# A change to a kernel

A Trainium2 kernel in raw Bass. Each change is traced through the code before it is run; then its result is given, and at the end why.

## The inputs

From the reference program:

~~~python
kernel_name = 'mk_xattn_ffn_d1_seqx_r4_062af2'
~~~

The reference program's inputs, by name, type and shape:

~~~text
x: float32 [2, 1024, 256]
ctx_1024: float32 [2, 77, 256]
mask_1x1xSxS2_ik0: int32 [1, 1, 1024, 77]
L0_xattn_Wq: float32 [256, 256]
L0_xattn_bq: float32 [256]
L0_xattn_Wk: float32 [256, 256]
L0_xattn_bk: float32 [256]
L0_xattn_Wv: float32 [256, 256]
L0_xattn_bv: float32 [256]
L0_xattn_Wo: float32 [256, 256]
L0_xattn_bo: float32 [256]
L0_ffn_w_router: float32 [256, 8]
L0_ffn_w1: float32 [8, 256, 1024]
L0_ffn_b1: float32 [8, 1024]
L0_ffn_w2: float32 [8, 1024, 256]
L0_ffn_b2: float32 [8, 256]
~~~

## The kernel

This version passes the check below. Parts that the changes do not touch are left out, as marked.

~~~python
from contextlib import ExitStack
import concourse.bass as bass
from concourse import mybir
ALU = mybir.AluOpType
ACT = mybir.ActivationFunctionType
AX = mybir.AxisListType
F32 = mybir.dt.float32
F32R = mybir.dt.float32r
F16 = mybir.dt.float16
BF16 = mybir.dt.bfloat16
I32 = mybir.dt.int32
U32 = mybir.dt.uint32
P = 128
NEG = -1.0e30
# ... lines 15 to 34 left out
def xattn_moe_kernel(nc, x, ctx_in, mask, Wq, bq, Wk, bk, Wv, bv, Wo, bo, w_router, w1, b1, w2, b2, out):
    NB, SQ, D = x.shape
    NK = ctx_in.shape[1]
    NE, _, HID = w1.shape
    NH = 16
    DH = D // NH
    KT = D // P
    MT = HID // P
    NTOK = NB * SQ
    NT = NTOK // P
    TPB = SQ // P
    G = 2
    GT = G * P
    NM = NT // G
# ... lines 49 to 54 left out
    KV = NK + 1
    NP = NH // 2
    SR = 3 * DH
    SK = 2 * SR
    MROW = 96
    VW = 3 * DH + 1
    VS = 64
# ... lines 62 to 68 stand in the diff
    mask_v = mask.rearrange("a b (t p) k -> p (a b t) k", p=P)
    TOK, GATE, XW = D, D + 1, D + 2
    xe = nc.dram_tensor("expert_in", (SLOTS, XW), F32, kind="Internal").ap()
    xe_v = xe.rearrange("(c t p) d -> p c t d", t=G, p=P)
    qscr = nc.dram_tensor("q_by_head", (QB, D, 3, GT), F32, kind="Internal").ap()
    kscr = nc.dram_tensor("k_by_head", (D, 3, NB * NK), F32, kind="Internal").ap()
    with ExitStack() as es:
        def sb_in(stack, name, shape, dt=F32):
            return stack.enter_context(nc.sbuf_tensor(name, shape, dt))
        def sb(name, shape, dt=F32):
            return sb_in(es, name, shape, dt)
        def sem(name):
            return es.enter_context(nc.semaphore(name))
        identf = sb("identf", [P, P])
        identb = sb("identb", [P, P], BF16)
        before = sb("before", [P, P], BF16)
# ... lines 85 to 88 left out
        tokid = sb("tokid", [P, NT, 2])
# ... lines 90 to 102 left out
        wvT = ft("wvT", [P, KT, D])
# ... lines 104 to 106 left out
        bv_b = ft("bv_b", [KV, D])
        bo3 = ft("bo3", [3, D])
        bo_p = ft("bo_p", [3, 4, D])
        vf = ft("vf", [KV, NB * D])
        vrest = ft("vrest", [KV, 2, NB * D])
# ... lines 112 to 119 left out
        def at_(name, shape, dt=F32):
            return sb_in(ea, name, shape, dt)
        wqT = at_("wqT", [P, KT, D])
        woT = at_("woT", [P, KT, D])
        cT = at_("cT", [P, KT, NB, KV])
        bo_h = at_("bo_h", [3, 3, D], BF16)
        bscale = at_("bscale", [P, 1])
        vcat = at_("vcat", [KV, NB, NH, VW], BF16)
        mraw = at_("mraw", [P, TPB, NK], I32)
        mb = at_("mb", [P, TPB, KV], BF16)
        mmx = at_("mmx", [P, TPB * P], BF16)
# ... lines 131 to 141 stand in the diff
        xn = at_("xn", [P, G, D])
        xT = at_("xT", [P, KT, GT])
        qh = at_("qh", [P, KT, GT], F32R)
        ql = at_("ql", [P, KT, GT], F32R)
        nm = at_("nm", [P, G, NH])
        mhl = at_("mhl", [P, G, 2 * NH], BF16)
        osum = at_("osum", [P, NH, DH])
        rinv = at_("rinv", [P, NH])
        o = at_("o", [P, G, D])
# ... lines 151 to 156 left out
        rows = at_("rows", [P, 2, G, 2, XW])
# ... lines 158 to 175 left out
        gt = at_("gt", [P, 2, G, 2])
# ... lines 177 to 188 left out
        ps = es.enter_context(nc.psum_tensor("ps", [P, 8, 512], F32))
        SC, ST, PV, XA, XB = 0, 2, 4, 6, 7
# ... lines 191 to 195 left out
        S = {n: sem(n) for n in (
            "const_ready", "const_step", "sel_ready", "zrow_ready", "kst_clear",
            "x_loaded0", "x_loaded1", "x_loaded2", "wq_loaded", "wk_loaded", "wv_loaded", "wo_loaded", "c_loaded",
            "bv_loaded", "bo_loaded", "wr_loaded", "b2_loaded", "bias_loaded", "mask_loaded",
            "wq_turned", "wk_turned", "wv_turned", "wo_turned", "c_turned", "bias_turned", "mask_turned",
            "wq_copied", "wk_copied", "wv_copied", "wo_copied", "c_copied", "bias_copied", "mask_copied",
# ... lines 202 to 215 left out
        def vpart(i):
            return vcat[:, :, :, i * DH:(i + 1) * DH]
        def vview(t_):
            return t_.rearrange("p (b h d) -> p b h d", b=NB, h=NH)
        def wait_apart(eng):
            eng.nop(nofuse=True)
        def toks(m):
            return slice(m * G, (m + 1) * G)
        @block.sync
        def _(sp):
# ... lines 226 to 229 left out
            sp.dma_start(bv_b[:], bv.rearrange("(a d) -> a d", a=1).partition_broadcast(KV)).then_inc(S["bv_loaded"], 16)
            sp.dma_start(wnat[:, 3], Wo.rearrange("(r p) d -> p r d", p=P)).then_inc(S["wo_loaded"], 16)
            sp.dma_start(bo3[:], bo.rearrange("(a d) -> a d", a=1).partition_broadcast(3)).then_inc(S["bo_loaded"], 16)
# ... lines 233 to 243 left out
            def load_q(m):
                slot = m % QB
                sp.wait_ge(S["q_stored"], 48 * (m + 1))
                if m >= QB:
                    sp.wait_ge(S["b_ready"], NG * (m - QB + 1))
# ... lines 249 to 316 left out
        def _(pool):
# ... lines 318 to 323 left out
            g.affine_select(out=identf[:], in_=identf[:], compare_op=ALU.not_equal, fill=1.0, base=0,
                            pattern=[[-1, P]], channel_multiplier=1).then_inc(S["const_ready"], 1)
            g.affine_select(out=identb[:], in_=identb[:], compare_op=ALU.not_equal, fill=1.0, base=0,
                            pattern=[[-1, P]], channel_multiplier=1).then_inc(S["const_ready"], 1)
            g.affine_select(out=bscale[:], in_=bscale[:], compare_op=ALU.not_equal, fill=float(NK), base=-NK,
                            pattern=[[0, 1]], channel_multiplier=1).then_inc(S["const_ready"], 1)
            def inverse_std(m_, r_, tag, done, n, per):
                pool.wait_ge(S[tag], 2 * G * (n + 1))
                g.tensor_scalar(r_[:], m_[:, :, 1], EPS, None, ALU.add).then_inc(S[done], 1)
                pool.wait_ge(S[done], per * n + 1)
                g.tensor_tensor(r_[:], r_[:], mhalf[:], ALU.pow).then_inc(S[done], 1)
            def norm1(m):
                inverse_std(mv, rstd, "stat_step", "rstd_ready", m, 2)
                if m < 3:
                    return
                pool.wait_ge(S["rstd_ready"], 2 * (m + 1))
                pool.wait_ge(S["xT_ready"], m)
                g.tensor_tensor(xn[:], xs[:, toks(m), :], mv[:, :, 0:1].to_broadcast([P, G, D]),
                                ALU.subtract).then_inc(S["xn_ready"], 1)
                pool.wait_ge(S["xn_ready"], 2 * m + 1)
                g.tensor_tensor(xn[:], xn[:], rstd[:].unsqueeze(2).to_broadcast([P, G, D]),
                                ALU.mult).then_inc(S["xn_ready"], 1)
# ... lines 346 to 352 left out
            g.affine_select(out=ek_sel[:], in_=ek_sel[:], compare_op=ALU.not_equal, fill=1.0, base=0,
                            pattern=[[0, NH], [-1, KV]], channel_multiplier=1).then_inc(S["sel_ready"], 1)
            for part in range(2):
                pool.wait_ge(S["sel_ready"], 2 + part)
                g.affine_select(out=ek_sel[:], in_=ek_sel[:], compare_op=ALU.not_equal, fill=1.0, base=-(MROW + part * NH),
                                pattern=[[-1, NH], [0, KV]], channel_multiplier=1).then_inc(S["sel_ready"], 1)
            pool.wait_ge(S["const_ready"], 3)
            g.tensor_copy(vcat[:, :, :, 3 * DH:VW], bscale[0:KV].unsqueeze(1).unsqueeze(1).to_broadcast([KV, NB, NH, 1])
# ... lines 361 to 367 stand in the diff
            g.memset(zrow[:, GATE:GATE + 1], 0.0).then_inc(S["zrow_ready"], 1)
            g.memset(before[:], 1.0)
# ... lines 370 to 374 left out
            g.iota(tokid[:], pattern=[[P, NT], [0, 2]], base=0, channel_multiplier=1,
                   allow_small_or_imprecise_dtypes=True).then_inc(S["const_step"], 1)
            pool.wait_ge(S["const_step"], 2)
            g.affine_select(out=before[:], in_=before[:], compare_op=ALU.is_gt, fill=0.0, base=0,
                            pattern=[[1, P]], channel_multiplier=-1).then_inc(S["const_step"], 1)
# ... lines 380 to 386 stand in the diff
                inverse_std(mv2, rstd2, "stat2_step", "rstd2_step", n, 4)
                g.tensor_scalar(nmean2[:], mv2[:, :, 0], -1.0, None, ALU.mult).then_inc(S["rstd2_step"], 1)
                pool.wait_ge(S["rstd2_step"], 4 * n + 3)
                g.tensor_tensor(nbias2[:], nmean2[:], rstd2[:], ALU.mult).then_inc(S["rstd2_step"], 1)
            def running(n):
                pool.wait_ge(S["oh_ready"], 2 * (n + 1))
                if n > 0:
                    pool.wait_ge(S["pos_ready"], n)
                g.tensor_tensor(run[:, 0, :], run[:, 1, :], ohs[:, 1, :], ALU.add).then_inc(S["run_step"], 1)
                pool.wait_ge(S["run_step"], 3 * n + 1)
                g.tensor_tensor(ohs[:], oh[:, n % 2, :, 0, :], oh[:, n % 2, :, 1, :], ALU.add).then_inc(S["run_step"], 1)
                pool.wait_ge(S["run_step"], 3 * n + 2)
                g.tensor_tensor(run[:, 1, :], run[:, 0, :], ohs[:, 0, :], ALU.add).then_inc(S["run_ready"], 1)
# ... lines 400 to 405 stand in the diff
                    g.tensor_tensor(pick[:, t], oh[:, n % 2, t], slotv[:, t, :].unsqueeze(1).to_broadcast([P, 2, NE]),
                                    ALU.mult).then_inc(S["pick_ready"], 1)
            def dispatch(n):
                base = n * 4
                pool.wait_ge(S["sk_ready"], n + 1)
                pool.wait_ge(S["run_step"], 3 * (n + 1))
# ... lines 412 to 422 stand in the diff
                g.tensor_copy(sidx[:, n % 2], kp[:]).then_inc(S["route_step"], 1)
                pool.wait_ge(S["route_step"], base + 4)
                pool.wait_ge(S["xn2_ready"], 2 * (n + 1))
                wait_apart(pool)
                for t in range(G):
                    for k in range(2):
                        g.indirect_dma_start(xe, bass.IndirectOffsetOnAxis(ap=sidx[:, n % 2, t, k:k + 1], axis=0),
                                             rows[:, n % 2, t, k, :], None, bounds_check=SLOTS - 1,
# ... lines 431 to 450 stand in the diff
                pool.wait_ge(S["xc_loaded%d" % par], at((half + 1) * 16))
                if later(c, 1):
                    scattered(par, half)
                wait_apart(pool)
                g.tensor_copy(ctok[:, par, :], xc[:, par, :, TOK])
                g.tensor_copy(cgate[:, par, :], xc[:, par, :, GATE]).then_inc(S["tags_ready"], 1)
            def scattered(par, n):
# ... lines 458 to 473 left out
            pool.wait_ge(S["x1_stored"], 16 * (NM // 2))
# ... lines 475 to 500 left out
        def _(act):
# ... lines 502 to 507 left out
            act.dma_start(mraw[:], mask_v).then_inc(S["mask_loaded"], 16)
# ... lines 509 to 511 left out
            a.activation(wkT[:].rearrange("p k d -> p (k d)"), ps[:, 1, :], ACT.Copy).then_inc(S["wk_copied"], 1)
            act.wait_ge(S["c_turned"], 1)
            a.activation(cT[:, :, :, 0:NK], ps[:, 2, 0:KT * NB * NK].rearrange("p (k b c) -> p k b c", k=KT, b=NB),
                         ACT.Copy).then_inc(S["c_copied"], 1)
            act.wait_ge(S["wq_turned"], 1)
            a.activation(wqT[:].rearrange("p k d -> p (k d)"), ps[:, 0, :], ACT.Copy).then_inc(S["wq_copied"], 1)
            act.wait_ge(S["bias_turned"], 1)
            a.activation(bcol[:], ps[:, 4, 0:NE * MT + 2 * KT], ACT.Copy).then_inc(S["bias_copied"], 1)
            xz = xe[0:SLOTS, :].rearrange("(p r) d -> p (r d)", p=P)
            def clear_rows(i):
                act.wait_ge(S["zrow_ready"], 1)
                act.dma_start(xz[:, i * 8 * XW:(i + 1) * 8 * XW].rearrange("p (r d) -> p r d", d=XW),
                              zrow[:].unsqueeze(1).to_broadcast([P, 8, XW])).then_inc(S["zero_done"], 16)
            def copy_xT(m):
                act.wait_ge(S["xT_ready"], m + 1)
                if m > 0:
                    act.wait_ge(S["q_ready"], m)
                a.activation(xT[:].rearrange("p k t -> p (k t)"), ps[:, XA, :], ACT.Copy).then_inc(S["xT_copied"], 1)
            def head_q(m):
                act.wait_ge(S["q_ready"], m + 1)
                if m > 0:
                    act.wait_ge(S["q_stored"], 48 * m)
                for r in range(KT):
                    ins = a.activation(qh[:, r, :], bank(XB, KT)[:, r, :], ACT.Identity, bias=bcol[:, nb1 + r:nb1 + r + 1])
                ins.then_inc(S["q_head"], 1)
            def exps(m, q):
                u = NG * m + q
                act.wait_ge(S["b_ready"], u + 1)
# ... lines 540 to 550 stand in the diff
            def copy_oT(m):
                act.wait_ge(S["oT_ready"], m + 1)
                if m > 0:
                    act.wait_ge(S["wo_ready"], m)
                a.activation(oT[:].rearrange("p k t -> p (k t)"), ps[:, XA, :], ACT.Copy).then_inc(S["oT_copied"], 1)
            def normal2(n):
                act.wait_ge(S["rstd2_step"], 4 * (n + 1))
                if n >= 2:
                    act.wait_ge(S["scattered%d" % (n % 2)], n // 2 * (2 * G * 16))
# ... lines 560 to 562 left out
            def copy_x2T(n):
# ... lines 564 to 566 left out
                a.activation(x2T[:].rearrange("p k t -> p (k t)"), ps[:, XA, :], ACT.Copy).then_inc(S["x2T_copied"], 1)
            def copy_mT(m):
                act.wait_ge(S["mT_ready"], m + 1)
                cs = slice((m % MPB) * GT, (m % MPB + 1) * GT)
                a.activation(mmx[MROW:MROW + 2 * NH, cs], bank16(SC)[MROW:MROW + 2 * NH, 0:GT], ACT.Copy).then_inc(S["mT_copied"], 1)
            def gate_exp(n):
                act.wait_ge(S["gd_ready"], n + 1)
                a.activation(ge[:], gd[:], ACT.Exp).then_inc(S["ge_ready"], 1)
            def head(e, par, half):
# ... lines 576 to 582 left out
                a.activation(wh[par][:, hs], wraw[:, hs], ACT.Copy).then_inc(S["w_head"], 1)
            copy_xT(0)
            head_q(0)
            act.wait_ge(S["wv_turned"], 1)
            a.activation(wvT[:].rearrange("p k d -> p (k d)"), ps[:, 5, :], ACT.Copy).then_inc(S["wv_copied"], 1)
            copy_xT(1)
# ... lines 589 to 622 stand in the diff
                    head(0, 0, i - 4)
                if n >= 0:
# ... lines 625 to 630 stand in the diff
                if 1 <= i <= 2:
                    clear_rows(3 * (i - 1) + 2)
                if i < NM:
                    exps(i, 6)
                if 0 <= w < NM:
# ... lines 636 to 641 stand in the diff
                    gate_exp(n)
            def ffn_xT(c, par):
                act.wait_ge(S["fxT_ready"], at(c + 1))
                a.activation(xTh[:, par, :], ps[:, 6, :], ACT.Copy).then_inc(S["fxT_head"], 1)
            def ffn_h(e, c, par):
                for i in range(MT // 2):
# ... lines 648 to 658 left out
                    a.activation(hh[:, par, 2 * i * CH:2 * (i + 1) * CH], hf[:, i % 2, :],
                                 ACT.Copy).then_inc(S["h_head"], 1)
# ... lines 661 to 679 left out
        def _(dve):
            v = nc.vector
            nb1 = NE * MT
            def stats(src, s_, m_, tag, n):
                for t in range(G):
                    v.bn_stats(s_[:, t, :], src(t)).then_inc(S[tag], 1)
# ... lines 686 to 688 left out
            def stats1(m):
                if m <= 2:
                    dve.wait_ge(S["x_loaded%d" % m], 16)
                if m > 0:
                    dve.wait_ge(S["xn_ready"], 2 * m)
                stats(lambda t: xs[:, m * G + t, :], st, mv, "stat_step", m)
            def normal1(m):
                dve.wait_ge(S["rstd_ready"], 2 * (m + 1))
                if m > 0:
                    dve.wait_ge(S["xT_ready"], m)
                for t in range(G):
                    v.tensor_scalar(xn[:, t, :], xs[:, m * G + t, :], mv[:, t, 0:1], rstd[:, t:t + 1],
                                    ALU.subtract, ALU.mult).then_inc(S["xn_ready"], 1)
            def rest_q(m):
                dve.wait_ge(S["q_head"], m + 1)
                if m > 0:
                    dve.wait_ge(S["q_stored"], 48 * m)
                for r in range(KT):
                    ins = v.scalar_tensor_tensor(out=ql[:, r, :], in0=bank(XB, KT)[:, r, :],
                                                 scalar=bcol[:, nb1 + r:nb1 + r + 1], in1=qh[:, r, :].bitcast(F32),
                                                 op0=ALU.add, op1=ALU.subtract)
                ins.then_inc(S["q_rest"], 1)
            def maximum(m, p, bank_no=SC):
                dve.wait_ge(S["a_ready"], PAIRS * m + p + 1)
                if m > 0 and p == 0:
                    dve.wait_ge(S["mhl_step"], 2 * m)
                v.tensor_reduce(nm[:, :, 4 * p:4 * p + 4],
                                ps[:, bank_no:bank_no + 2, 0:4 * KV].rearrange("p t (h k) -> p t h k", k=KV), AX.X,
                                ALU.max, negate=True).then_inc(S["max_ready"], 1)
            def split_max(m):
                dve.wait_ge(S["max_ready"], PAIRS * (m + 1))
                if m > 0:
                    dve.wait_ge(S["mT_ready"], m)
                v.tensor_copy(mhl[:, :, 0:NH], nm[:]).then_inc(S["mhl_step"], 1)
# ... lines 723 to 729 stand in the diff
                                ALU.subtract).then_inc(S["lo_ready"], 1)
            def sum_o(m, t):
# ... lines 732 to 735 left out
                pv = ps[:, PV:PV + 2, :].rearrange("p b c -> p (b c)").rearrange("p (h c) -> p h c", h=NH)
                v.tensor_reduce(osum[:], pv[:, :, 0:3 * DH].rearrange("p h (s d) -> p h d s", s=3), AX.X,
                                ALU.add).then_inc(S["norm_step"], 1)
                v.reciprocal(rinv[:], pv[:, :, 3 * DH]).then_inc(S["norm_step"], 1)
            def divide_o(m, t):
# ... lines 741 to 744 left out
                v.tensor_tensor(o[:, t, :].rearrange("p (h d) -> p h d", h=NH), osum[:],
                                rinv[:].unsqueeze(2).to_broadcast([P, NH, DH]), ALU.mult).then_inc(S["o_done"], 1)
            def residual(n):
                dve.wait_ge(S["wo_ready"], n + 1)
                v.tensor_tensor(xs[:, toks(n), :], bank(XB, G), xs[:, toks(n), :], ALU.add).then_inc(S["x1_ready"], 1)
# ... lines 750 to 754 left out
            def slot_values(n):
                dve.wait_ge(S["pos_ready"], n + 1)
                if n > 0:
                    dve.wait_ge(S["pick_ready"], 2 * n)
                v.tensor_tensor(slotv[:], ps[:, SC + 1, PO_AT:PO_AT + G * NE].rearrange("p (t e) -> p t e", t=G),
                                base_e[:].unsqueeze(1).to_broadcast([P, G, NE]), ALU.add).then_inc(S["slot_ready"], 1)
            def picked(n):
                dve.wait_ge(S["pick_ready"], 2 * (n + 1))
                if n > 0:
                    dve.wait_ge(S["route_step"], 4 * n)
                v.tensor_reduce(sk[:], pick[:], AX.X, ALU.add).then_inc(S["sk_ready"], 1)
            def route(n):
                dve.wait_ge(S["lg_ready"], n + 1)
                v.tensor_copy(lg[:], ps[:, SC + 1, LG_AT:LG_AT + G * NE].rearrange("p (t e) -> p t e", t=G)).then_inc(S["lg_copied"], 1)
# ... lines 769 to 783 left out
                for t in range(G):
                    v.tensor_tensor(oh[:, n % 2, t], ek[:, t, :].unsqueeze(2).to_broadcast([P, 2, NE]),
                                    iota_e[:].unsqueeze(1).to_broadcast([P, 2, NE]),
                                    ALU.is_equal).then_inc(S["oh_ready"], 1)
            def gates(n):
                dve.wait_ge(S["ge_ready"], n + 1)
                v.tensor_scalar(g1[:], ge[:], 1.0, None, ALU.add).then_inc(S["gate_step"], 1)
# ... lines 791 to 793 left out
                v.reciprocal(gt[:, n % 2, :, 0], g1[:]).then_inc(S["gate_step"], 1)
                dve.wait_ge(S["gate_step"], 2 * n + 2)
                v.tensor_tensor(gt[:, n % 2, :, 1], ge[:], gt[:, n % 2, :, 0], ALU.mult).then_inc(S["gates_ready"], 1)
# ... lines 797 to 801 left out
            def v_rest(i):
                dve.wait_ge(S["vpart_step"], 2 * i + 2)
                whole = vview(vrest[:, 0, :]) if i else vview(vf[:])
# ... lines 805 to 814 stand in the diff
                ins = v.tensor_scalar(ktf[:, r, :].rearrange("p (b k) -> p b k", b=NB),
                                      ps[:, 3, r * NB * KV:(r + 1) * NB * KV].rearrange("p (b k) -> p b k", b=NB)[:, :, 0:NK],
                                      bcol[:, nb1 + KT + r:nb1 + KT + r + 1], DH ** -0.5, ALU.add, ALU.mult)
            ins.then_inc(S["k_step"], 1)
            dve.wait_ge(S["k_step"], 1)
# ... lines 820 to 832 stand in the diff
            normal1(2)
# ... lines 834 to 854 stand in the diff
                v.tensor_copy(bo_h[:, 1, :], bo_p[:, 0, :]).then_inc(S["bo_step"], 1)
                dve.wait_ge(S["bo_step"], 3)
                v.tensor_tensor(bo_p[:, 1, :], bo_p[:, 0, :], bo_h[:, 1, :], ALU.subtract).then_inc(S["bo_step"], 1)
                v.tensor_scalar(bo_p[:, 2, :], bo_h[:, 0, :], identf[0:3, 0:1], None, ALU.mult).then_inc(S["bo_step"], 1)
                dve.wait_ge(S["bo_step"], 5)
                v.scalar_tensor_tensor(out=bo_p[:, 3, :], in0=bo_h[:, 1, :], scalar=identf[0:3, 1:2], in1=bo_p[:, 2, :],
                                       op0=ALU.mult, op1=ALU.add).then_inc(S["bo_step"], 1)
                dve.wait_ge(S["bo_step"], 6)
                v.scalar_tensor_tensor(out=bo_h[:, 2, :], in0=bo_p[:, 1, :], scalar=identf[0:3, 2:3], in1=bo_p[:, 3, :],
# ... lines 864 to 917 stand in the diff
            slot_values(NM - 1)
            picked(NM - 1)
            def ffn_xT(c, par):
                dve.wait_ge(S["fxT_head"], at(c + 1))
                v.tensor_tensor(xTl[:, par, :], ps[:, 6, :], xTh[:, par, :].bitcast(F32),
# ... lines 923 to 929 left out
            def ffn_y(e, c, par, half):
# ... lines 931 to 933 left out
                v.tensor_tensor(yb[:, par], ps[:, 4 + par, :].rearrange("p (t d) -> p t d", t=G),
                                b2_b[:, at(e), :].unsqueeze(1).to_broadcast([P, G, D]), ALU.add).then_inc(S["y_copied"], 1)
# ... lines 936 to 963 left out
        def _(pe):
            T = nc.tensor
# ... lines 966 to 969 left out
            def turn_weight(w, b, done):
                for k in range(KT):
                    for r in range(KT):
                        ins = T.transpose(ps[:, b, k * D + r * P:k * D + (r + 1) * P],
                                          wnat[:, w, r, k * P:(k + 1) * P], identf[:])
                ins.then_inc(S[done], 1)
# ... lines 976 to 981 left out
            def turn_xn(m):
                pe.wait_ge(S["xn_ready"], 2 * (m + 1))
                if m > 0:
                    pe.wait_ge(S["xT_copied"], m)
                if m >= 4:
                    pe.wait_ge(S["oT_copied"], m - 3)
                turn_macro(lambda t: xn[:, t, :], "xT_ready")
            def project_q(m):
                pe.wait_ge(S["xT_copied"], m + 1)
                if m > 0:
                    pe.wait_ge(S["q_rest"], m)
                if m >= 4:
                    pe.wait_ge(S["x1_ready"], m - 3)
                for r in range(KT):
                    for k in range(KT):
                        ins = T.matmul(bank(XB, KT)[:, r, :], wqT[:, k, r * P:(r + 1) * P], xT[:, k, :],
                                       start=(k == 0), stop=(k == KT - 1))
                ins.then_inc(S["q_ready"], 1)
            def scores(m, p, bank_no=SC, before_=1):
                b = m // MPB
                if p == 0:
                    pe.wait_ge(S["qs_loaded%d" % (m % QB)], 16 * (m // QB + 1))
                    if m > 0:
# ... lines 1005 to 1012 stand in the diff
                    dst = ps[:, bank_no + t, 0:4 * KV]
                    ts = slice(t * P, (t + 1) * P)
                    T.matmul(dst, identb[:], mb[:, (m % MPB) * G + t, :].unsqueeze(1).to_broadcast([P, 4, KV]),
                             start=True, stop=False)
                    for j in range(2):
                        pr = 2 * p + j
                        ins = T.matmul(ps[:, bank_no + t, j * 2 * KV:(j + 1) * 2 * KV], qs[:, m % QB, pr, ts],
                                       kst[:, b, 2 * pr:2 * pr + 2, :].rearrange("p h k -> p (h k)"),
                                       start=False, stop=(j == 1))
                ins.then_inc(S["a_ready"], 1)
# ... lines 1023 to 1027 left out
            def scores_t(m, q):
# ... lines 1029 to 1031 left out
                if u >= 2:
                    pe.wait_ge(S["exp_done"], u - 1)
                cs = slice((m % MPB) * GT, (m % MPB + 1) * GT)
                for s in range(2):
                    dst = ps[0:KV, ST + q % 2, s * GT:(s + 1) * GT]
# ... lines 1037 to 1039 left out
            def times_v(m, t):
                k = 2 * m + t
                if t == 0:
                    pe.wait_ge(S["exp_done"], NG * (m + 1))
                    pe.wait_ge(S["lo_ready"], NS * (m + 1))
                if k > 0:
                    pe.wait_ge(S["norm_step"], 2 * k)
                b = m // MPB
# ... lines 1048 to 1057 stand in the diff
            def turn_o(m):
                pe.wait_ge(S["o_done"], 2 * (m + 1))
                pe.wait_ge(S["xT_copied"], min(m + 4, NM))
# ... lines 1061 to 1063 left out
            def project_o(m):
                pe.wait_ge(S["oT_copied"], m + 1)
                pe.wait_ge(S["q_rest"], min(m + 4, NM))
                if m > 0:
                    pe.wait_ge(S["x1_ready"], m)
                for t in range(G):
                    ts = slice(t * P, (t + 1) * P)
                    dst = bank(XB, G)[:, t, :]
                    T.matmul(dst, onesb[0:3, :], bo_h[:, 2, :], start=True, stop=False)
                    for k in range(KT):
                        ins = T.matmul(dst, oT[:, k, ts], woT[:, k, :], start=False, stop=(k == KT - 1))
                ins.then_inc(S["wo_ready"], 1)
            def turn_x2(n):
                pe.wait_ge(S["xn2_ready"], 2 * (n + 1))
                pe.wait_ge(S["oT_copied"], n + 1)
                pe.wait_ge(S["xT_copied"], min(n + 5, NM))
                turn_macro(lambda t: rows[:, n % 2, t, 0, :], "x2T_ready")
            def logits(n):
# ... lines 1082 to 1088 stand in the diff
                        ins = T.matmul(ps[:, SC + 1, LG_AT + t * NE:LG_AT + (t + 1) * NE],
                                       x2T[:, k, t * P:(t + 1) * P], wr[:, k, :],
                                       start=(k == 0), stop=(k == KT - 1))
                ins.then_inc(S["lg_ready"], 1)
# ... lines 1093 to 1100 stand in the diff
                    ins = T.matmul(dst, onesb[:], run[:, t, :], start=False, stop=True)
                ins.then_inc(S["pos_ready"], 1)
            pe.wait_ge(S["const_ready"], 1)
            pe.wait_ge(S["wk_loaded"], 16)
            turn_weight(1, 1, "wk_turned")
            pe.wait_ge(S["c_loaded"], 16)
            for k in range(KT):
                for b in range(NB):
                    ins = T.transpose(ps[:, 2, (k * NB + b) * NK:(k * NB + b + 1) * NK],
                                      cnat[:, b, k * P:(k + 1) * P], identf[0:NK, 0:NK])
            ins.then_inc(S["c_turned"], 1)
            pe.wait_ge(S["wq_loaded"], 16)
            turn_weight(0, 0, "wq_turned")
# ... lines 1114 to 1119 stand in the diff
                for k in range(KT):
# ... lines 1121 to 1129 stand in the diff
            pe.wait_ge(S["mask_ready"], 1)
            pe.wait_ge(S["const_ready"], 2)
            for t in range(TPB):
# ... lines 1133 to 1163 stand in the diff
                    pe.wait_ge(S["v32_step"], 2 + NB)
                    pe.wait_ge(S["v_split"], 1)
# ... lines 1166 to 1171 stand in the diff
                    project_q(f)
                if nxt:
                    scores(i + 1, 0)
                if units:
                    scores_t(i, 2)
                if nxt:
                    scores(i + 1, 1)
                if units:
# ... lines 1180 to 1192 left out
                if units:
                    scores_t(i, 6)
                if tail:
                    turn_o(w)
                if nxt:
                    turn_max(i + 1)
                if i == 0:
                    pe.wait_ge(S["wr_loaded"], 16)
                    pe.wait_ge(S["bo_ready"], 1)
# ... lines 1202 to 1216 stand in the diff
                    pe.wait_ge(S["fxT_rest"], at(c))
                for k in range(KT):
                    for t in range(G):
                        ins = T.transpose(ps[:, 6, k * CH + t * P:k * CH + (t + 1) * P],
# ... lines 1221 to 1283 left out
~~~

## The check

Each version is built for the chip and then run in the instruction-level simulator with its race detector on. The run must end, and the outputs must be finite and agree with the reference within bounds. A version can fail by a data race, a semaphore race, a deadlock, NaN or inf, wrong values, a read of memory that it has not written, or a refusal by the build. The simulator fills memory that was never written with NaN and refuses most reads of bytes that still belong to an earlier tile. The race detector takes semaphore waits and drains, with what follows from them, as order. Queue order serves between TensorE's matmuls and transposes, except in the row-tile case below; on another engine it does not order a compute instruction's write after an earlier compute instruction's read, whatever the distance. It also counts as data races, when nothing orders them, two engines on one PSUM bank and 32-partition quadrant, reads included; two matmuls from different row tiles of one tiling mode into one bank and quadrant; and two Pool instructions in which different Q7 cores both read or both write the same 16 partitions, the cores being counted from each operand's start partition. A wait on an engine's compute instruction covers its earlier compute instructions. Most reads of SBUF or PSUM bytes last written under another tensor's name are refused, padding included.

## Change 1, to the kernel above

~~~diff
--- before.py
+++ after.py
@@ -62,7 +62,9 @@
     NG = NH // 2
     PAIRS = 4
     QB = 3
-    NS = NG // 2
+    SPLIT = (0, 1, 2, 4, 5, 6)
+    PLAIN = (3, 7)
+    NS, NF = len(SPLIT), len(PLAIN)
     x_v = x.rearrange("b (t p) d -> p (b t) d", p=P)
     out_v = out.rearrange("b (t p) d -> p (b t) d", p=P)
     out_rows = out.rearrange("b s d -> (b s) d")
@@ -131,11 +133,11 @@
         ek_sel = at_("ek_sel", [P, NH, KV], BF16)
         kst = at_("kst", [SK, NB, NH, KV], F32R)
         qs = at_("qs", [SK, QB, NP, GT], F32R)
-        v32 = at_("v32", [KV, NB, NS, 2, VW])
+        v32 = at_("v32", [KV, NB, NF, 2, VW])
         phi = at_("phi", [KV, 2, NS, 2 * GT], F16)
         plo = at_("plo", [KV, 2, NS, 2 * GT], F16)
         pf = at_("pf", [KV, 2, 2 * GT])
-        pn = at_("pn", [KV, 2, NS, 2 * GT])
+        pn = at_("pn", [KV, 2, NF, 2 * GT])
         st = at_("st", [P, G, 6])
         mv = at_("mv", [P, G, 2])
         rstd = at_("rstd", [P, G])
@@ -361,7 +363,7 @@
                           ).then_inc(S["vpart_step"], 1)
             g.memset(v32[:], 0.0).then_inc(S["v32_step"], 1)
             pool.wait_ge(S["v32_step"], 1)
-            g.tensor_copy(v32[:, :, :, :, 3 * DH:VW], bscale[0:KV].unsqueeze(1).unsqueeze(1).to_broadcast([KV, NB, 2 * NS, 1])
+            g.tensor_copy(v32[:, :, :, :, 3 * DH:VW], bscale[0:KV].unsqueeze(1).unsqueeze(1).to_broadcast([KV, NB, 2 * NF, 1])
                           .rearrange("p b (j s) a -> p b j s a", s=2)).then_inc(S["v32_step"], 1)
             g.memset(zrow[:, 0:TOK], 0.0)
             g.memset(zrow[:, TOK:TOK + 1], float(NTOK))
@@ -380,7 +382,7 @@
             pool.wait_ge(S["vf_ready"], 1)
             for b in range(NB):
                 g.tensor_copy(v32[:, b, :, :, 0:DH],
-                              vf[:, b * D:(b + 1) * D].rearrange("p (j s d) -> p j s d", s=4, d=DH)[:, :, 2:4, :]
+                              vf[:, b * D:(b + 1) * D].rearrange("p (j s d) -> p j s d", s=NH // NF, d=DH)[:, :, NH // NF - 2:, :]
                               ).then_inc(S["v32_step"], 1)
             g.memset(acc[:], 0.0).then_inc(S["acc_clear"], 1)
             def norm2(n):
@@ -400,6 +402,12 @@
                 if n >= 2:
                     pool.wait_ge(S["route_step"], 4 * (n - 1))
                 g.tensor_scalar(eb[:, n % 2], ek[:], float(CAP), None, ALU.mult).then_inc(S["run_step"], 1)
+            def tag_rows(n):
+                pool.wait_ge(S["gates_ready"], n + 1)
+                if n >= 2:
+                    pool.wait_ge(S["scattered%d" % (n % 2)], n // 2 * (2 * G * 16))
+                g.tensor_copy(rows[:, n % 2, :, :, TOK], tokid[:, toks(n), :])
+                g.tensor_copy(rows[:, n % 2, :, :, GATE], gt[:, n % 2])
             def picks(n):
                 pool.wait_ge(S["slot_ready"], n + 1)
                 for t in range(G):
@@ -412,11 +420,6 @@
                 g.tensor_tensor(pos[:], sk[:], eb[:, n % 2], ALU.subtract).then_inc(S["route_step"], 1)
                 pool.wait_ge(S["route_step"], base + 1)
                 g.tensor_scalar(kp[:], pos[:], float(CAP), float(SLOTS), ALU.is_ge, ALU.mult).then_inc(S["route_step"], 1)
-                pool.wait_ge(S["gates_ready"], n + 1)
-                if n >= 2:
-                    pool.wait_ge(S["scattered%d" % (n % 2)], n // 2 * (2 * G * 16))
-                g.tensor_copy(rows[:, n % 2, :, :, TOK], tokid[:, toks(n), :])
-                g.tensor_copy(rows[:, n % 2, :, :, GATE], gt[:, n % 2])
                 pool.wait_ge(S["route_step"], base + 2)
                 g.tensor_tensor(kp[:], kp[:], sk[:], ALU.add).then_inc(S["route_step"], 1)
                 pool.wait_ge(S["route_step"], base + 3)
@@ -431,20 +434,21 @@
                                              oob_is_err=False).then_inc(S["scattered%d" % (n % 2)], 16)
             for i in range(NM + 2):
                 n = i - 2
+                if n >= 1:
+                    tag_rows(n - 1)
                 if n >= 0:
                     norm2(n)
-                if i + 3 < NM:
-                    norm1(i + 3)
-                if n >= 0 and i < NM:
-                    running(n)
                 if n >= 1:
                     picks(n - 1)
                 if n == 1:
                     pool.wait_ge(S["zero_done"], 16 * (SLOTS // P // 8))
                 if n >= 1:
                     dispatch(n - 1)
-                if n >= 0 and i >= NM:
+                if i + 3 < NM:
+                    norm1(i + 3)
+                if n >= 0:
                     running(n)
+            tag_rows(NM - 1)
             picks(NM - 1)
             dispatch(NM - 1)
             def tags(c, par, half):
@@ -540,11 +544,12 @@
                 if m >= 2 and q == 0:
                     act.wait_ge(S["pv_ready"], 2 * (m - 1))
                 src = ps[0:KV, ST + q % 2, :]
-                if q % 2:
-                    a.activation(pn[:, m % 2, q // 2, :], src, ACT.Exp).then_inc(S["exp_done"], 1)
+                if q in PLAIN:
+                    a.activation(pn[:, m % 2, PLAIN.index(q), :], src, ACT.Exp).then_inc(S["exp_done"], 1)
                     return
-                v_ = NS * m + q // 2
-                a.activation(phi[:, m % 2, q // 2, :], src, ACT.Exp)
+                j = SPLIT.index(q)
+                v_ = NS * m + j
+                a.activation(phi[:, m % 2, j, :], src, ACT.Exp)
                 if v_ >= 2:
                     act.wait_ge(S["lo_ready"], v_ - 1)
                 a.activation(pf[:, v_ % 2, :], src, ACT.Exp).then_inc(S["exp_done"], 1)
@@ -589,34 +594,26 @@
             act.wait_ge(S["mask_turned"], 1)
             a.activation(mmx[0:KV, :], bank16(2)[0:KV, :], ACT.Copy).then_inc(S["mask_copied"], 1)
             head_q(1)
-            act.wait_ge(S["wo_turned"], 1)
-            a.activation(woT[:].rearrange("p k d -> p (k d)"), ps[:, 5, :], ACT.Copy).then_inc(S["wo_copied"], 1)
-            copy_xT(2)
-            head_q(2)
-            act.wait_ge(S["vf_ready"], 1)
-            a.activation(vpart(0), vview(vf[:]), ACT.Copy).then_inc(S["vpart_step"], 1)
             copy_mT(0)
             for i in range(NM + 2):
                 f, w, n = i + 2, i - 1, i - 2
                 if i < NM:
                     exps(i, 0)
-                if i == 0:
-                    act.wait_ge(S["vpart_step"], 3)
-                    a.activation(vpart(1), vview(vrest[:, 0, :]), ACT.Copy).then_inc(S["vpart_step"], 1)
                 if 1 <= i <= 2:
                     clear_rows(3 * (i - 1))
-                if 3 <= f < NM:
+                if f < NM:
                     copy_xT(f)
                 if i < NM:
                     exps(i, 1)
+                if i == 0:
+                    act.wait_ge(S["vf_ready"], 1)
+                    a.activation(vpart(0), vview(vf[:]), ACT.Copy).then_inc(S["vpart_step"], 1)
+                if i < NM:
                     exps(i, 2)
-                if 3 <= f < NM:
+                if f < NM:
                     head_q(f)
                 if i < NM:
                     exps(i, 3)
-                if i == 0:
-                    act.wait_ge(S["vpart_step"], 5)
-                    a.activation(vpart(2), vview(vrest[:, 1, :]), ACT.Copy).then_inc(S["v_split"], 1)
                 if 1 <= i <= 2:
                     clear_rows(3 * (i - 1) + 1)
                 if 4 <= i <= 5:
@@ -625,6 +622,12 @@
                     normal2(n)
                 if i < NM:
                     exps(i, 4)
+                if i == 0:
+                    act.wait_ge(S["wo_turned"], 1)
+                    a.activation(woT[:].rearrange("p k d -> p (k d)"), ps[:, 5, :], ACT.Copy).then_inc(S["wo_copied"], 1)
+                    act.wait_ge(S["vpart_step"], 3)
+                    a.activation(vpart(1), vview(vrest[:, 0, :]), ACT.Copy).then_inc(S["vpart_step"], 1)
+                if i < NM:
                     exps(i, 5)
                 if n >= 0:
                     copy_x2T(n)
@@ -636,6 +639,9 @@
                     copy_oT(w)
                 if i + 1 < NM:
                     copy_mT(i + 1)
+                if i == 0:
+                    act.wait_ge(S["vpart_step"], 5)
+                    a.activation(vpart(2), vview(vrest[:, 1, :]), ACT.Copy).then_inc(S["v_split"], 1)
                 if i < NM:
                     exps(i, 7)
                 if n >= 0:
@@ -723,7 +729,7 @@
                 dve.wait_ge(S["mhl_step"], 2 * m + 1)
                 v.tensor_tensor(mhl[:, :, NH:2 * NH], nm[:], mhl[:, :, 0:NH], ALU.subtract).then_inc(S["mhl_step"], 1)
             def rest_p(m, j):
-                dve.wait_ge(S["exp_done"], NG * m + 2 * j + 1)
+                dve.wait_ge(S["exp_done"], NG * m + SPLIT[j] + 1)
                 if m >= 2 and j == 0:
                     dve.wait_ge(S["pv_ready"], 2 * (m - 1))
                 v.tensor_tensor(plo[:, m % 2, j, :], pf[:, j % 2, :], phi[:, m % 2, j, :],
@@ -805,10 +811,23 @@
                 for b in range(NB):
                     ins = v.tensor_tensor(vview(vrest[:, i, :])[:, b], whole[:, b], vpart(i)[:, b], ALU.subtract)
                 ins.then_inc(S["vpart_step"], 1)
+            def values():
+                dve.wait_ge(S["v_projected"], 1)
+                dve.wait_ge(S["bv_loaded"], 16)
+                dve.wait_ge(S["const_ready"], 3)
+                for b in range(NB):
+                    ins = v.scalar_tensor_tensor(out=vf[:, b * D:(b + 1) * D], in0=bv_b[:], scalar=bscale[0:KV],
+                                                 in1=ps[0:KV, 4, b * D:(b + 1) * D], op0=ALU.mult, op1=ALU.add)
+                ins.then_inc(S["vf_ready"], 1)
             stats1(0)
             dve.wait_ge(S["c_copied"], 1)
             v.tensor_reduce(cT[:, :, :, NK:KV], cT[:, :, :, 0:NK], AX.X, ALU.add).then_inc(S["c_summed"], 1)
             normal1(0)
+            stats1(1)
+            dve.wait_ge(S["mask_loaded"], 16)
+            v.tensor_scalar(mb[:, :, 0:NK], mraw[:], 0.0, NEG, ALU.is_equal, ALU.mult).then_inc(S["mask_step"], 1)
+            rest_q(0)
+            normal1(1)
             dve.wait_ge(S["k_projected"], 1)
             dve.wait_ge(S["bias_copied"], 1)
             for r in range(KT):
@@ -820,13 +839,8 @@
             v.tensor_copy(kth[:], ktf[:]).then_inc(S["k_split"], 1)
             dve.wait_ge(S["k_split"], 1)
             v.tensor_tensor(ktl[:], ktf[:], kth[:].bitcast(F32), ALU.subtract).then_inc(S["k_split"], 1)
-            stats1(1)
-            dve.wait_ge(S["mask_loaded"], 16)
-            v.tensor_scalar(mb[:, :, 0:NK], mraw[:], 0.0, NEG, ALU.is_equal, ALU.mult).then_inc(S["mask_step"], 1)
-            normal1(1)
             dve.wait_ge(S["mask_step"], 1)
             v.tensor_reduce(mrow[:], mb[:, :, 0:NK], AX.X, ALU.max).then_inc(S["mask_step"], 1)
-            rest_q(0)
             dve.wait_ge(S["mask_step"], 2)
             v.tensor_scalar(mb[:, :, NK], mrow[:], -1.0, NEG, ALU.is_ge, ALU.mult).then_inc(S["mask_ready"], 1)
             stats1(2)
@@ -834,21 +848,12 @@
             rest_q(1)
             maximum(0, 0, SC)
             maximum(0, 1, ST)
-            dve.wait_ge(S["v_projected"], 1)
-            dve.wait_ge(S["bv_loaded"], 16)
-            dve.wait_ge(S["const_ready"], 3)
-            for b in range(NB):
-                ins = v.scalar_tensor_tensor(out=vf[:, b * D:(b + 1) * D], in0=bv_b[:], scalar=bscale[0:KV],
-                                             in1=ps[0:KV, 4, b * D:(b + 1) * D], op0=ALU.mult, op1=ALU.add)
-            ins.then_inc(S["vf_ready"], 1)
             maximum(0, 2, SC)
             maximum(0, 3, ST)
             split_max(0)
-            rest_q(2)
-            v_rest(0)
-            dve.wait_ge(S["bo_loaded"], 16)
-            v.tensor_copy(bo_h[:, 0, :], bo3[:]).then_inc(S["bo_step"], 1)
             def rest_bo():
+                dve.wait_ge(S["bo_loaded"], 16)
+                v.tensor_copy(bo_h[:, 0, :], bo3[:]).then_inc(S["bo_step"], 1)
                 dve.wait_ge(S["bo_step"], 1)
                 v.tensor_tensor(bo_p[:, 0, :], bo3[:], bo_h[:, 0, :], ALU.subtract).then_inc(S["bo_step"], 1)
                 dve.wait_ge(S["bo_step"], 2)
@@ -864,54 +869,56 @@
                                        op0=ALU.mult, op1=ALU.add).then_inc(S["bo_ready"], 1)
             for i in range(NM + 2):
                 f, w, n = i + 2, i - 1, i - 2
-                units, nxt, front, tail, slots = i < NM, i + 1 < NM, 3 <= f < NM, 0 <= w < NM, n >= 0
-                if slots and i >= NM:
-                    slot_values(n - 1)
+                units, nxt, front, tail, slots = i < NM, i + 1 < NM, f < NM, 0 <= w < NM, n >= 0
                 if slots:
                     residual(n)
                     stats2(n)
                 if units:
                     rest_p(i, 0)
+                if i == 0:
+                    values()
                 if tail:
                     sum_o(w, 0)
-                if nxt:
-                    maximum(i + 1, 0)
+                if n >= 1:
+                    slot_values(n - 1)
+                if units:
+                    rest_p(i, 1)
                 if front:
                     rest_q(f)
                 if nxt:
-                    maximum(i + 1, 1)
+                    maximum(i + 1, 0)
                 if tail:
                     divide_o(w, 0)
+                if n >= 1:
+                    picked(n - 1)
+                if nxt:
+                    maximum(i + 1, 1)
                 if units:
-                    rest_p(i, 1)
+                    rest_p(i, 2)
                 if i == 0:
-                    v_rest(1)
-                if slots and i >= NM:
-                    picked(n - 1)
+                    v_rest(0)
                 if nxt:
                     maximum(i + 1, 2)
                 if tail:
                     sum_o(w, 1)
+                if units:
+                    rest_p(i, 3)
                 if nxt:
                     maximum(i + 1, 3)
                     split_max(i + 1)
                 if tail:
                     divide_o(w, 1)
-                if units:
-                    rest_p(i, 2)
+                if i == 0:
+                    v_rest(1)
                 if i + 3 < NM:
                     stats1(i + 3)
                 if units:
-                    rest_p(i, 3)
+                    rest_p(i, 4)
+                    rest_p(i, 5)
                 if i == 0:
                     rest_bo()
                 if slots:
                     route(n)
-                    if n >= 1 and i < NM:
-                        slot_values(n - 1)
-                if slots:
-                    if n >= 1 and i < NM:
-                        picked(n - 1)
                     gates(n)
                 if 4 <= i <= 5:
                     rest(0, 0, i - 4)
@@ -1005,8 +1012,7 @@
                         pe.wait_ge(S["mT_copied"], m)
                     if m >= 4:
                         pe.wait_ge(S["lg_copied"], m - 3)
-                    if m >= 5:
-                        pe.wait_ge(S["slot_ready"], m - 4)
+                        pe.wait_ge(S["slot_ready"], m - 3)
                 if PAIRS * m + p >= before_:
                     pe.wait_ge(S["max_ready"], PAIRS * m + p + 1 - before_)
                 for t in range(G):
@@ -1048,10 +1054,12 @@
                 pv = ps[:, PV:PV + 2, :].rearrange("p b c -> p (b c)").rearrange("p (h c) -> p h c", h=NH)
                 for h in range(NH):
                     q, at0 = h // 2, (h % 2) * GT + t * P
-                    dst, j = pv[:, h, 0:VW], q // 2
-                    if q % 2:
+                    dst = pv[:, h, 0:VW]
+                    if q in PLAIN:
+                        j = PLAIN.index(q)
                         ins = T.matmul(dst, pn[:, m % 2, j, at0:at0 + P], v32[:, b, j, h % 2, :], start=True, stop=True)
                     else:
+                        j = SPLIT.index(q)
                         T.matmul(dst, phi[:, m % 2, j, at0:at0 + P], vcat[:, b, h, :], start=True, stop=False)
                         ins = T.matmul(dst, plo[:, m % 2, j, at0:at0 + P], vcat[:, b, h, :], start=False, stop=True)
                 ins.then_inc(S["pv_ready"], 1)
@@ -1082,7 +1090,6 @@
                 pe.wait_ge(S["x2T_copied"], n + 1)
                 if n > 0:
                     pe.wait_ge(S["lg_copied"], n)
-                if n >= NM - 2:
                     pe.wait_ge(S["slot_ready"], n)
                 for t in range(G):
                     for k in range(KT):
@@ -1093,8 +1100,6 @@
             def positions(n):
                 pe.wait_ge(S["run_ready"], n + 1)
                 pe.wait_ge(S["lg_copied"], n + 1)
-                if n > 0:
-                    pe.wait_ge(S["slot_ready"], n)
                 for t in range(G):
                     dst = ps[:, SC + 1, PO_AT + t * NE:PO_AT + (t + 1) * NE]
                     T.matmul(dst, before[:], ohs[:, t, :], start=True, stop=False)
@@ -1114,6 +1119,9 @@
             nrow = NE * MT + 2 * KT
             pe.wait_ge(S["bias_loaded"], 48)
             T.transpose(ps[:, 4, 0:nrow], brow[:], identf[0:nrow, 0:nrow]).then_inc(S["bias_turned"], 1)
+            turn_xn(0)
+            pe.wait_ge(S["wq_copied"], 1)
+            project_q(0)
             pe.wait_ge(S["wk_copied"], 1)
             pe.wait_ge(S["c_summed"], 1)
             for r in range(KT):
@@ -1121,9 +1129,6 @@
                     ins = T.matmul(ps[:, 3, r * NB * KV:(r + 1) * NB * KV], wkT[:, k, r * P:(r + 1) * P],
                                    cT[:, k].rearrange("p b c -> p (b c)"), start=(k == 0), stop=(k == KT - 1))
             ins.then_inc(S["k_projected"], 1)
-            turn_xn(0)
-            pe.wait_ge(S["wq_copied"], 1)
-            project_q(0)
             pe.wait_ge(S["wv_loaded"], 16)
             turn_weight(2, 5, "wv_turned")
             turn_xn(1)
@@ -1133,31 +1138,27 @@
                 ins = T.transpose(bank16(2)[0:KV, t * P:(t + 1) * P], mb[:, t, :], identb[:])
             ins.then_inc(S["mask_turned"], 1)
             project_q(1)
-            turn_xn(2)
             pe.wait_ge(S["kst_loaded"], 16 * 4)
             pe.wait_ge(S["mask_copied"], 1)
-            scores(0, 0, SC, 2)
-            scores(0, 1, ST, 2)
-            pe.wait_ge(S["bias_copied"], 1)
-            pe.wait_ge(S["wv_copied"], 1)
-            for b in range(NB):
-                for k in range(KT):
-                    ins = T.matmul(ps[0:KV, 4, b * D:(b + 1) * D], cT[:, k, b, :], wvT[:, k, :],
-                                   start=(k == 0), stop=(k == KT - 1))
-            ins.then_inc(S["v_projected"], 1)
-            scores(0, 2, SC, 2)
-            scores(0, 3, ST, 2)
-            pe.wait_ge(S["wo_loaded"], 16)
-            turn_weight(3, 5, "wo_turned")
+            for p in range(PAIRS):
+                scores(0, p, (SC, ST)[p % 2], 2)
             turn_max(0)
-            project_q(2)
             pe.wait_ge(S["sel_ready"], 4)
             pe.wait_ge(S["mask_copied"], 1)
             for i in range(NM + 2):
                 f, w, n = i + 2, i - 1, i - 2
-                units, nxt, front, tail, slots = i < NM, i + 1 < NM, 3 <= f < NM, 0 <= w < NM, n >= 0
+                units, nxt, front, tail, slots = i < NM, i + 1 < NM, f < NM, 0 <= w < NM, n >= 0
                 if units:
                     scores_t(i, 0)
+                if i == 0:
+                    pe.wait_ge(S["wv_copied"], 1)
+                    for b in range(NB):
+                        for k in range(KT):
+                            ins = T.matmul(ps[0:KV, 4, b * D:(b + 1) * D], cT[:, k, b, :], wvT[:, k, :],
+                                           start=(k == 0), stop=(k == KT - 1))
+                    ins.then_inc(S["v_projected"], 1)
+                    pe.wait_ge(S["wo_loaded"], 16)
+                    turn_weight(3, 5, "wo_turned")
                 if front:
                     turn_xn(f)
                 if i == 1:
@@ -1166,6 +1167,8 @@
                     pe.wait_ge(S["vpart_step"], 5)
                 if tail:
                     times_v(w, 0)
+                if n >= 1:
+                    positions(n - 1)
                 if units:
                     scores_t(i, 1)
                 if front:
@@ -1202,15 +1205,12 @@
                     pe.wait_ge(S["const_step"], 3)
                     pe.wait_ge(S["wo_copied"], 1)
                 if slots:
-                    if n >= 1 and i < NM:
-                        positions(n - 1)
                     logits(n)
                 if units:
                     scores_t(i, 7)
                 if tail:
                     project_o(w)
-                if slots and i >= NM - 1:
-                    positions(n)
+            positions(NM - 1)
             def turn_x(c, par, half):
                 pe.wait_ge(S["xc_loaded%d" % par], at((half + 1) * 16))
                 if later(c, 0):
~~~

### Trace

1. The diff, hunk by hunk.
- Constants: SPLIT has 6 units, PLAIN has (3, 7), so NS=6 and NF=2.
- v32 and pn are sized by NF; phi and plo by NS.
- Pool: the v32 ones column and value copy are re-indexed.
- Pool: `tag_rows` leaves `dispatch`; the loop order changes (norm1 and running last).
- ACT: `exps` indexes through SPLIT/PLAIN; copy_xT(2), head_q(2), woT and vpart(0) move into i=0, and vpart(1) and vpart(2) move later in it.
- DVE: `rest_p` waits by SPLIT and is now called six times a trip; `values()`, `v_rest`, `slot_values` and `picked` move, and `rest_bo` takes in the bo_loaded wait and the first bo_h copy.
- PE: the slot_ready waits in scores, logits and positions change; times_v indices; K projection after project_q(0); V projection, Wo turn and turn_xn(2) in i=0; positions(n-1) early.

2. Space and shapes. KT*GT fills a 512-word bank, so D=256, KT=2, DH=16, VW=49; NB*D in bank 4 fits with NB=2. Per partition, phi and plo each go from 8192 to 12288 B, pn from 16384 to 8192, and v32 from 3136 to 1568. The net is -1568 B, so no space question remains.

3. Does v32 hold the right heads? PLAIN q=3,7 means heads 6,7,14,15. The copy uses `s=NH // NF`=8 and `[:, :, NH // NF - 2:, :]`, giving slots 6,7 of j=0 and 1, which are those heads. times_v reads `v32[:, b, j, h % 2, :]` with j=PLAIN.index(q). The ones broadcast has 2*NF=4 entries, split into j,s. Columns DH:3*DH stay zero from the memset, so the three-part sum is right. v32_step still reaches 2+NB.

4. pf, phi, plo. `v_ = NS * m + j`; rest_p reads `pf[:, j % 2, :]`, and NS=6 is even, so the parities agree. For v_=2 the wait is lo_ready 1, i.e. rest_p(0,0). For m=1, j=0, v_=6 waits for 5, i.e. rest_p(0,4). rest_p(m,j) waits for NG*m+SPLIT[j]+1, exactly the increment of exps(m,SPLIT[j]); phi was written earlier on ACT and is covered. times_v waits for lo_ready NS*(m+1)=6(m+1) and exp_done 8(m+1). Reuse of phi, plo and pn at m>=2 stays behind pv_ready 2(m-1).

5. Prelude. PE: bias transpose, turn_xn(0), project_q(0), K projection, Wv turn, turn_xn(1). DVE: c_summed, normal1(0), stats1(1), mask, rest_q(0), normal1(1), then k_projected. project_q(0) needs xT_copied 1 and wq_copied, both ahead of head_q(0) on ACT, so rest_q(0) can proceed. normal1(1) needs xT_ready 1, given. Is bcol ready for rest_q(0), now ahead of the bias_copied wait? It waits for q_head, and ACT wrote bcol earlier; head_q itself waits for q_ready, which follows PE's xT_copied wait, which covers the bcol write. Closed.

6. Banks in the prelude. scores(0,1,ST) writes banks 2 and 3. Bank 2's reader is covered by mask_copied; bank 3's DVE read feeds kst and turn order puts kst_loaded first. The V projection writes bank 4 without `bias_copied`: its wait on wv_copied names a later ACT instruction than the bias copy, so that read is covered. Bank 5 is rewritten by the Wo turn after the same wv_copied. times_v(0,0) at i=1 rewrites 4 and 5 after wo_copied and v32_step, the latter following vf_ready.

7. Can i=0 deadlock? PE: scores_t(0,0), V projection, Wo turn, turn_xn(2), scores_t(0,1), project_q(2), scores(1,0), scores_t(0,2). ACT: exps 0, copy_xT(2), exps 1, vf_ready, vpart(0), exps 2, head_q(2). DVE: rest_p(0,0), values, rest_p(0,1), rest_q(2). project_q(2) needs xT_copied 3, before ACT's vf wait; values needs only v_projected and exp 0. scores(1,1) needs max_ready 5, after rest_q(2), after exps 2, whose scores_t(0,2) is already issued. No cycle there.

8. vpart chain: Pool 1, vpart(0) 2, v_rest(0) 3, vpart(1) 4, v_rest(1) 5, vpart(2). ACT waits for 3 after exps 4; DVE reaches v_rest(0) after rest_p(0,2), which needs exp_done 3. ACT waits for 5 after exps 6; exps 6 (v_=5) needs lo_ready 4, rest_p(0,3), which needs exp_done 5. v_rest(1) needs only vpart(1), so ACT can reach vpart(2). rest_p(0,4) and (0,5) follow. PE waits for vpart_step 5 and v_split only at i=1. Closed.

9. Middle trip i=5, n=3, w=4. exps(5,6) needs rest_p(5,3), behind maximum(6,2) and sum_o(4,1). The PE lines placing scores(6,2) and times_v(4,1) are left out; visible is that they stand before scores_t(5,6), which needs only exps(5,4). normal2(3) is also before exps(5,4), so turn_x2(3) does not close a cycle.

10. Bank 1 shared by scores, logits and positions. positions(2) at i=5 needs run_ready 3 and lg_copied 3. Is the dropped slot_ready wait missed? logits(2), earlier on PE, waited for slot_ready 2, so slot_values(1) has read its columns. The last maximum(5,3) read is covered if turn_max(5) waits for its split; that wait line is left out, though its operand mhl requires it. Next scores(6,0) waits for slot_ready m-3=3 and lg_copied 3: slot_values(2) is complete. logits(3) waits for slot_ready 3. First trip i=3: positions(0), then scores(4,0) needs slot_ready 1. Last: logits(NM-1) waits for slot_ready NM-1, then positions(NM-1). Closed.

11. Pool order at i=5: tag_rows(2), norm2(3), picks(2), dispatch(2), norm1(8) if present, running(3). tag_rows(2) needs gates_ready 3 and scattered0 at 64, which is dispatch(0)'s four DMAs. dispatch(2) needs run_step 9, exactly three per running(0..2). Are the tag writes ordered before the scatter? They carry no increment, but `pool.wait_ge(S["route_step"], base + 4)` waits for a later Pool instruction and covers them. The Trainium skill warns, on its GPSIMD page, that consecutive Pool instructions are no barrier between cores; this semaphore wait supplies it. sidx reuse is still behind the scattered wait, now in tag_rows.

12. Pool against DVE and PE. slot_values(2) needs positions(2), which needs running(2) from i=4, after route(2). picked(2) needs picks(2), which needs norm2(3) and stats2(3), issued at DVE's start. running(3) needs route(3) at DVE's end, and nothing DVE does before it needs running(3). turn_xn(7) at i=5 needs norm1(7) from i=4, behind stats1(7) and dispatch(1). stats1(8), where it exists, needs xn_ready 16 from norm1(7). Overwrites: slotv is behind pick_ready, pick behind slot_ready, ohs behind pos_ready, eb behind route_step. At the end tag_rows, picks and dispatch(NM-1) match slot_values and picked(NM-1).

13. rest_bo keeps bo_step's 1 to 6 sequence, with the bo_loaded wait now at its head; PE waits for bo_ready at the end of i=0. SP's q-store and kst-load order is left out; q(2) now depends on scores(0), so only that unseen order could stall it.

14. Weighing: no printed line yields a fault. The riskiest new access is positions(n-1) writing bank 1 without its own slot_ready wait; `pe.wait_ge(S["slot_ready"], n)` in the preceding logits closes it, and scores' `slot_ready, m - 3` closes the other side. The forecast is a pass, with residual doubt over the omitted SP order.

Verdict before the run: it passes the check (chance of passing: 83 in 100).

### Result

The version passed the check. It also gave the right result on a Trainium2 chip.

## Why change 1 passed

A near version deadlocked:

~~~text
DeadlockException: Deadlock detected!
simulate(): machine quiescent with 48 timeline(s) still parked — deadlock:
  core 0 I-1254: parked on SemWait { wait: SyncWait { sync_type: semaphore, id: 140, ant_name: Some("vf_ready"), wait_mode: sem_ge_imm, wait_value: Some(1), wait_reg: None }, receive_overhead_ns: 8 }
  core 0 I-2529: parked on SemWait { wait: SyncWait { sync_type: semaphore, id: 153, ant_name: Some("q_head"), wait_mode: sem_ge_imm, wait_value: Some(3), wait_reg: None }, receive_overhead_ns: 11 }
[cut]
~~~

From that version to this one:

~~~diff
--- before.py
+++ after.py
@@ -876,4 +876,6 @@
                 if units:
                     rest_p(i, 0)
+                if i == 0:
+                    values()
                 if tail:
                     sum_o(w, 0)
@@ -886,6 +888,4 @@
                 if nxt:
                     maximum(i + 1, 0)
-                if i == 0:
-                    values()
                 if tail:
                     divide_o(w, 0)
~~~

A place that is easily broken is DVE's order in trip i=0.

- ACT runs `act.wait_ge(S["vf_ready"], 1)` and `vpart(0)` after `exps(0, 1)` and before `exps(0, 2)` and `head_q(2)`. So `q_head` cannot reach 3 before `vf_ready` reaches 1.
- `vf_ready` comes from `values()` on DVE. `rest_q(2)` on DVE opens with `dve.wait_ge(S["q_head"], m + 1)`, which is 3.

This version puts `values()` straight after `rest_p(i, 0)`. It needs only `v_projected`, `bv_loaded`, `const_ready` and that `rest_p`, whose wait is `exp_done` 1. PE issues the V projection right after `scores_t(0, 0)`. Nothing on that path needs `q_head` 3.

The near version calls `values()` after `maximum(i + 1, 0)`, hence after `rest_q(2)`. DVE then waits for `q_head` 3, ACT for `vf_ready` 1, and neither can move. The message shows both waits. It names no engines: `q_head` 3 is the value that DVE's `rest_q(2)` waits for, though SP's lines are left out and may hold such a wait too. The `vf_ready` wait shown is likely ACT's, since Pool waits for the same value.

The rule is from the code: each engine passes its waits in program order, so a producer must not stand behind a wait that its own result releases.

The trace in hindsight. The forecast was right. Step 7 decided it: it set out the i=0 orders and noted "values needs only v_projected and exp 0", the ordering that the near version breaks. It did not spell out the reverse edge, `vf_ready` to `head_q(2)` to `rest_q(2)`, and step 14 ranked another access as riskiest.

The word "now" in step 13 misleads: before the change `project_q(2)` already stood after `scores(0, ...)` on PE, and only `turn_xn(2)` stood ahead of them.

Step 10 rested the end of `maximum(5,3)` on a left-out wait in `turn_max(5)`. A printed line closes it: `positions(2)` waits `lg_copied` 3, set by `route(2)`, which DVE issues in trip 4 after `maximum(5, 3)`. Step 9 rested partly on left-out PE lines, and step 13 left the SP order open. The pass settles both as to deadlock in the simulator, and the chip run gave the right result.

To carry over. When one-time work moves into a pipelined loop, write down each engine's order for that trip and check that a producer such as `values()` stands before any wait whose increment its consumer issues only after waiting for it.
